# A change to a kernel

A Trainium2 kernel in raw Bass. Each change is traced through the code before it is run; then its result is given, and at the end why.

## The inputs

The reference program's inputs, by name, type and shape:

~~~text
L0_attn_x: float32 [8, 512, 256]
L0_attn_W_Q: float32 [16, 128, 256]
L0_attn_W_K: float32 [16, 128, 256]
L0_attn_W_V: float32 [16, 128, 256]
L0_attn_W_O: float32 [16, 256, 128]
L0_ffn_w_router: float32 [256, 128]
L0_ffn_w_gate: float32 [256, 1024]
L0_ffn_w_up: float32 [256, 1024]
L0_ffn_w_down: float32 [128, 256]
L0_ffn_amplitudes: float32 [128, 8, 2]
L0_ffn_expert_scale: float32 [128]
L0_ffn_shared_w_gate: float32 [256, 256]
L0_ffn_shared_w_up: float32 [256, 256]
L0_ffn_shared_w_down: float32 [256, 256]
L0_c: float32 [8, 256]
L0_wmod: float32 [256, 1536]
L1_attn_norm1_w: float32 [256]
L1_attn_wq: float32 [256, 128]
L1_attn_wk: float32 [256, 128]
L1_attn_wv: float32 [256, 256]
L1_attn_gk_w1: float32 [256, 16]
L1_attn_gk_w2: float32 [16, 128]
L1_attn_gk_b: float32 [128]
L1_attn_wg: float32 [256, 256]
L1_attn_gnorm_w: float32 [32]
L1_attn_wo: float32 [256, 256]
L1_attn_ffn_norm_w: float32 [256]
L1_attn_w_gate: float32 [256, 704]
L1_attn_w_up: float32 [256, 704]
L1_attn_w_down: float32 [704, 256]
L1_ffn_w_gate: float32 [256, 1024]
L1_ffn_w_up: float32 [256, 1024]
L1_ffn_w_down: float32 [1024, 256]
L1_c: float32 [8, 256]
L1_wmod: float32 [256, 1536]
~~~

## The kernel

This version passes the check below. Parts that the changes do not touch are left out, as marked.

~~~python
from contextlib import ExitStack
import concourse.bass as bass
from concourse import mybir
ALU = mybir.AluOpType
ACT = mybir.ActivationFunctionType
AX = mybir.AxisListType
F32 = mybir.dt.float32
F32R = mybir.dt.float32r
BF16 = mybir.dt.bfloat16
I32 = mybir.dt.int32
P = 128
B, S, D = 8, 512, 256
TILES = S // P
KD = D // P
NH, DH = 16, 128
PAIRS = NH // 2
LN_EPS = 1e-5
MODS = 6
SA, CA, GA, SB, CB, GB = range(MODS)
MASKED = -1.0e30
ROOT_MAGIC = 1597463007.0
class Signal:
    def __init__(self, sem, per, credit=0):
        self.sem, self.per, self.credit = sem, per, credit
    def done(self, r):
        return self.after(r, self.per)
    def after(self, r, k):
        return r * self.per + (self.credit + k)
    def before(self, r, k, back=1):
        return r * self.per + (self.credit + k - back * self.per)
def wait_on(eng, sem, value):
    eng.wait_ge(sem, value)
class Apart:
    passed = None
def wait_apart(eng, sem, value):
    eng.wait_ge(sem, value)
    eng.sem_inc(Apart.passed, 1)
def products(nc, out, still, moving, start, stop, **kw):
    nc.tensor.matmul(out, still[0], moving[0], start=start, stop=False, **kw)
    nc.tensor.matmul(out, still[0], moving[1], start=False, stop=False, **kw)
    return nc.tensor.matmul(out, still[1], moving[0], start=False, stop=stop, **kw)
def low(nc, out, whole, high):
    return nc.vector.tensor_tensor(out, whole, high.bitcast(F32), ALU.subtract)
class Alloc:
    def __init__(self, nc, ctx, prefix):
        self.nc, self.ctx, self.prefix, self.sems = nc, ctx, prefix, []
    def sb(self, name, shape, dt=F32):
        return self.ctx.enter_context(self.nc.sbuf_tensor(f"{self.prefix}_{name}", shape, dt))
    def ps(self, name, shape, dt=F32):
        return self.ctx.enter_context(self.nc.psum_tensor(f"{self.prefix}_{name}", shape, dt))
    def sem(self, name):
        self.sems.append(self.ctx.enter_context(self.nc.semaphore(f"{self.prefix}_{name}")))
        return self.sems[-1]
    def begin(self):
        self.body = ExitStack()
        return self.body.enter_context(self.nc.Block())
    def end(self):
        self.body.close()
        with self.nc.Block() as block:
            @block.sync
            def _(sp):
                for s in self.sems:
                    sp.sem_clear(s)
    def counted(self, name, per, credit=0):
        return Signal(self.sem(name), per, credit)
def modulation_stage(nc, io, keep):
    with ExitStack() as ctx:
        m = Alloc(nc, ctx, "mod")
        c_in = m.sb("c_in", [P, 2, KD, B])
        c_act = m.sb("c_act", [P, 2, KD, B])
        wmod = m.sb("wmod", [P, 2, KD, MODS * D])
# ... lines 72 to 80 stand in the diff
        cols_done = m.sem("cols_done")
        rows_done = m.sem("rows_done")
        rows_copied = m.sem("rows_copied")
        chain = m.sem("chain")
        rows_final = m.sem("rows_final")
        stored = m.sem("stored")
        block = m.begin()
# ... lines 88 to 98 stand in the diff
        def _(pool):
            nc.gpsimd.memset(keep["ident"][:], 0.0).then_inc(zeroed, 1)
            nc.gpsimd.memset(keep["causal"][:], 0.0).then_inc(zeroed, 1)
            pool.wait_ge(zeroed, 2)
            nc.gpsimd.affine_select(out=keep["ident"][:], in_=keep["ident"][:], compare_op=ALU.not_equal, fill=1.0,
                                    base=0, pattern=[[-1, P]], channel_multiplier=1).then_inc(consts_made, 1)
            last = keep["causal"][:, S - P:S]
            nc.gpsimd.affine_select(out=last, in_=last, compare_op=ALU.is_ge, fill=MASKED,
# ... lines 107 to 160 stand in the diff
        last = nc.vector.bn_stats(stats[:, t, :], x[:, t, :])
    link(last, wait_apart)
    for t in range(TILES):
        last = nc.vector.bn_aggr(mv[:, t, :], stats[:, t, :])
    link(last)
    return nc.vector.tensor_scalar(var_eps[:], mv[:, :, 1], LN_EPS, None, ALU.add)
def refine_root(nc, link, var_eps, tmp, rstd):
    link(nc.vector.tensor_tensor(tmp[:], rstd[:], rstd[:], ALU.mult))
    link(nc.vector.scalar_tensor_tensor(tmp[:], tmp[:], -0.5, var_eps[:], ALU.mult, ALU.mult))
    link(nc.vector.scalar_tensor_tensor(rstd[:], tmp[:], 1.5, rstd[:], ALU.add, ALU.mult))
def root_by_halving(nc, link, var_eps, tmp, rstd):
    link(nc.vector.tensor_scalar(rstd[:].bitcast(I32), var_eps[:].bitcast(I32), -0.5, ROOT_MAGIC, ALU.mult, ALU.add))
    for _ in range(3):
        refine_root(nc, link, var_eps, tmp, rstd)
def norm_rows(nc, x, xn, mv, rstd):
    for t in range(TILES):
        last = nc.vector.tensor_scalar(xn[:, t, :], x[:, t, :], mv[:, t, 0:1], rstd[:, t:t + 1],
                                       ALU.subtract, ALU.mult)
    return last
def transpose_rows(nc, out, xn, ident):
    for k in range(KD):
        for t in range(TILES):
            mm = nc.tensor.transpose(out[:, k, t * P:(t + 1) * P], xn[:, t, k * P:(k + 1) * P], ident[:])
    return mm
def attention_stage(nc, io, keep):
    scale = DH ** -0.5
    off = [P * (i * (i + 1) // 2) for i in range(TILES + 1)]
    pt_off = [0, 512, 896, 1152]
    pt_bank = [(0, 0), (1, 0), (2, 0), (2, 256)]
    pt_groups = [(0, 0, 512), (1, 512, 896), (2, 896, 1280)]
    s_place = [(0, 0), (0, P), (1, 0), (2, 0)]
    ident = keep["ident"]
    with ExitStack() as ctx:
        m = Alloc(nc, ctx, "att")
        w_qk = m.sb("w_qk", [P, NH, 4, KD * P], F32R)
        w_v = [m.sb(f"w_v{i}", [P, PAIRS, KD, 2 * DH], F32R) for i in "hl"]
        w_o = [m.sb(f"w_o{i}", [P, NH, D], F32R) for i in "hl"]
        raw = m.sb("raw", [P, 4, 512])
        staged = m.sb("staged", [P, 2, 4, KD * P], F32R)
        x_in = m.sb("x_in", [P, TILES, D])
        x_res = m.sb("x_res", [P, TILES, D])
        whole_hT = m.sb("whole_hT", [P, KD, S])
        gate = m.sb("gate", [P, D])
        hT = [m.sb(f"hT{i}", [P, KD, S], F32R) for i in "hl"]
        qkT = [m.sb(f"qkT{i}", [P, 2, S], F32R) for i in "hl"]
        v = [m.sb(f"v{i}", [P, TILES, 2 * DH], F32R) for i in "hl"]
        probs = m.sb("probs", [P, off[TILES]])
        probs_t = [m.sb(f"probs_t{i}", [P, off[TILES]], F32R) for i in "hl"]
        zT = [m.sb(f"zT{i}", [P, S], F32R) for i in "hl"]
        stats = m.sb("stats", [P, TILES, 6])
        mv = m.sb("mv", [P, TILES, 2])
        rstd = m.sb("rstd", [P, TILES])
        var_eps = m.sb("var_eps", [P, TILES])
        root_tmp = m.sb("root_tmp", [P, TILES])
        neg_top = m.sb("neg_top", [P, TILES])
        total = m.sb("total", [P, TILES])
        inv_total = m.sb("inv_total", [P, TILES])
        proj = m.ps("proj", [P, 2, 512])
        work = m.ps("work", [P, 3, 512])
        z_ps = m.ps("z_ps", [P, 512])
        o_ps = m.ps("o_ps", [P, TILES, D])
        x_loaded = m.counted("x_loaded", 16)
        res_loaded = m.counted("res_loaded", 32)
        raw_loaded = keep["raw_loaded"]
        w_high = m.counted("w_high", 4)
        w_split = m.counted("w_split", 4)
        stage_loaded = [m.counted(f"stage_loaded{a}", 16) for a in range(2)]
        link_n = m.counted("link_n", 13)
        o_used = m.counted("o_used", 1)
        link_h = m.counted("link_h", 1)
        ln_done = m.counted("ln_done", 1)
        ht_in_psum = m.counted("ht_in_psum", KD)
        ht_whole = m.counted("ht_whole", KD)
        ht_high = m.counted("ht_high", KD)
        ht_ready = m.counted("ht_ready", KD)
        qk_done = m.counted("qk_done", 2, credit=4)
        qk_high = m.counted("qk_high", 2)
        qk_low = m.counted("qk_low", 2)
        v_done = m.counted("v_done", 2)
        v_high = m.counted("v_high", 2)
# ... lines 241 to 256 left out
        def batches(eng, batch):
            batch(0, True)
            with eng.Fori(1, B - 1) as b:
                batch(b, True)
            batch(B - 1, False)
# ... lines 262 to 267 left out
        def _(sp):
# ... lines 269 to 293 left out
            with sp.Fori(1, B - 1) as b:
                batch(b, False, False)
            batch(B - 1, False, True)
            sp.wait_ge(y_done.sem, y_done.done(B - 1))
            sp.dma_start(tokens(io["x1"], B - 1), y).then_inc(y_stored.sem, 16)
            sp.wait_ge(y_stored.sem, y_stored.done(B - 1))
# ... lines 300 to 333 left out
        def _(pe):
            def transpose_x():
                for k in range(KD):
                    for t in range(TILES):
                        mm = nc.tensor.transpose(proj[:, k, t * P:(t + 1) * P], x_in[:, t, k * P:(k + 1) * P], ident[:])
                    mm.then_inc(ht_in_psum.sem, 1)
            def project_qk(r, a, v_before=None):
                pe.wait_ge(stage_loaded[a].sem, stage_loaded[a].after(r, 16))
                for w in range(2):
                    if v_before is not None:
                        pe.wait_ge(v_low.sem, v_low.after(v_before, w + 1))
                    for k in range(KD):
                        at = slice(k * P, (k + 1) * P)
# ... lines 347 to 349 left out
            def project_v(r, p, first):
                pe.wait_ge(w_split.sem, w_split.after(p, 4))
                for t in range(TILES):
                    if t % 2 == 0 and not first:
                        pe.wait_ge(qk_low.sem, qk_low.after(r * 2 + 1, t // 2 + 1))
                    for k in range(KD):
                        at = slice(t * P, (t + 1) * P)
# ... lines 357 to 361 left out
            def scores(g):
                pe.wait_ge(qk_low.sem, qk_low.after(g, 2))
                for i in range(TILES):
# ... lines 365 to 367 left out
                    at = slice(i * P, (i + 1) * P)
                    keys = slice(0, (i + 1) * P)
# ... lines 370 to 373 left out
            def transpose_probs(g):
                pe.wait_ge(probs_ready.sem, probs_ready.after(g, 1))
                for j in range(TILES):
                    bank, col = pt_bank[j]
                    for i in range(j, TILES):
                        c = col + (i - j) * P
                        mm = nc.tensor.transpose(work[:, bank, c:c + P], probs[:, off[i] + j * P:off[i] + (j + 1) * P], ident[:])
                    if j != 2:
                        mm.then_inc(pt_done.sem, 1)
            def times_v(g, r, a):
                pe.wait_ge(v_low.sem, v_low.after(r, 2))
                pe.wait_ge(pt_low.sem, pt_low.after(g, 3))
                for j in range(TILES):
                    at = slice(pt_off[j], pt_off[j] + S - j * P)
                    head = slice(a * DH, (a + 1) * DH)
# ... lines 389 to 391 left out
            def project_out(g, h, first):
                pe.wait_ge(z_low.sem, z_low.after(g, 1))
                for t in range(TILES):
                    at = slice(t * P, (t + 1) * P)
# ... lines 396 to 443 left out
        def _(act):
            def modulate(b):
                for k in range(KD):
                    mod = [keep["mod"][:, 0, n * KD + k, bass.ds(b, 1)] for n in (CA, SA)]
                    act.wait_ge(ht_in_psum.sem, ht_in_psum.after(b, k + 1))
                    nc.scalar.activation(whole_hT[:, k, :], proj[:, k, :], ACT.Identity, bias=mod[1], scale=mod[0]).then_inc(ht_whole.sem, 1)
# ... lines 450 to 493 left out
        def _(dve):
# ... lines 495 to 523 left out
            def pair(b, p, place):
                r = b * PAIRS + p
                start = place == "first" and isinstance(b, int) and b == 0
                for a in range(2):
                    g = r * 2 + a
                    for i in range(TILES):
# ... lines 530 to 533 left out
                        nc.vector.tensor_tensor_reduce(
                            out=probs[:, off[i]:off[i + 1]], in0=work[:, bank, col:col + n], in1=keep["causal"][:, S - n:S],
                            scale=-scale, scalar=3.0e38, op0=ALU.add, op1=ALU.min, accum_out=neg_top[:, i:i + 1]).then_inc(top_ready.sem, 1)
# ... lines 537 to 558 left out
            def add_residual(b):
# ... lines 560 to 566 left out
                nc.vector.tensor_tensor(y, y, x_res[:], ALU.add).then_inc(y_done.sem, 1)
# ... lines 568 to 587 left out
class SplitWeights:
    def __init__(self, nc, m, io, entries, raw):
        self.nc, self.io, self.entries, self.raw = nc, io, entries, raw
        self.at = {}
        n = 0
        for name, width in entries:
            self.at[name] = slice(n, n + width)
            n += width
        self.halves = [m.sb(f"weights{i}", [P, n], F32R) for i in "hl"]
        self.loaded = [m.sem(f"{name}_loaded") for name, _ in entries]
        self.high = m.sem("weights_high")
        self.ready = m.sem("weights_ready")
    def load(self, sp):
        for (name, _), sem in zip(self.entries, self.loaded):
            sp.dma_start(self.raw[:, self.at[name]], self.io[name]).then_inc(sem, 16)
    def split(self, dve):
        for n, (name, _) in enumerate(self.entries):
            at = self.at[name]
            dve.wait_ge(self.loaded[n], 16)
# ... lines 607 to 614 left out
def in_batches(eng, body):
    body(0, 0, True, False)
    with eng.Fori(0, B // 2 - 1) as i:
        body(i * 2 + 1, 1, False, False)
        body(i * 2 + 2, 0, False, False)
    body(B - 1, 1, False, True)
class NormedInput:
    def __init__(self, nc, m, io, keep, source, layer, scale, shift, ps, ps_free):
        self.nc, self.io, self.keep, self.source = nc, io, keep, source
        self.layer, self.scale, self.shift, self.ps, self.ps_free = layer, scale, shift, ps, ps_free
# ... lines 625 to 651 left out
        def link(ins, wait=wait_on):
# ... lines 653 to 659 left out
    def transpose(self, pe, b):
        pe.wait_ge(self.normed.sem, self.normed.after(b, 1))
        self.ps_free(pe, b)
        transpose_rows(self.nc, self.ps, self.xn, self.keep["ident"]).then_inc(self.in_psum.sem, 1)
    def modulate(self, act, b):
        act.wait_ge(self.in_psum.sem, self.in_psum.after(b, 1))
        for k in range(KD):
            mod = [self.keep["mod"][:, self.layer, n * KD + k, bass.ds(b, 1)] for n in (self.scale, self.shift)]
            last = self.nc.scalar.activation(self.whole_hT[:, k, :], self.ps[:, k, :], ACT.Identity, bias=mod[1], scale=mod[0])
# ... lines 669 to 674 left out
def moe_stage(nc, io, keep):
# ... lines 676 to 680 left out
    with ExitStack() as ctx:
# ... lines 682 to 708 left out
        gu = m.ps("gu", [P, 2, 2, 512])
        route_ps = m.ps("route_ps", [P, 512])
        mixed_ps = m.ps("mixed_ps", [P, 512])
        o_ps = m.ps("o_ps", [P, TILES, D])
# ... lines 713 to 743 left out
        xin = NormedInput(nc, m, io, keep, "x1", 0, CB, SB, o_ps[:].rearrange("p t d -> p (t d)").rearrange("p (k s) -> p k s", k=KD), lambda pe, b: None)
        block = m.begin()
        @block.sync
        def _(sp):
# ... lines 748 to 763 left out
            store(B - 1)
            sp.wait_ge(y_stored.sem, y_stored.after(B - 1, 16))
        @block.gpsimd
        def _(pool):
            def body(b, q, first, last):
                for t in range(TILES):
# ... lines 770 to 774 left out
                    nc.gpsimd.tensor_tensor(tree[:], base[:, s, 0:half], base[:, s, half:wide], ALU.add).then_inc(link_p.sem, 1)
                    pool.wait_ge(link_p.sem, link_p.after(n, 1))
                    nc.gpsimd.tensor_tensor(tree[:, 0:half // 2], tree[:, 0:half // 2], tree[:, half // 2:half], ALU.add).then_inc(link_p.sem, 1)
                    pool.wait_ge(link_p.sem, link_p.after(n, 2))
                    pool.wait_ge(mt_done.sem, mt_done.after(b, t - 1))
                    nc.gpsimd.tensor_tensor(mixed[:, s], tree[:, 0:inner], tree[:, inner:2 * inner], ALU.add).then_inc(mixed_done.sem, 1)
            in_batches(pool, body)
        @block.tensor
        def _(pe):
            def gate_up(b, t, q, c):
# ... lines 785 to 788 left out
                for g, name in enumerate(("ex_gate", "ex_up")):
                    for k in range(KD):
                        at = slice(t * P, (t + 1) * P)
# ... lines 792 to 795 left out
            def route(b, q):
                pe.wait_ge(xin.ready.sem, xin.ready.after(b, 1))
                for t in range(TILES):
                    for k in range(KD):
                        at = slice(t * P, (t + 1) * P)
# ... lines 801 to 803 left out
            def turn_routes(b):
                pe.wait_ge(routed.sem, routed.after(b, 1))
                for t in range(TILES):
                    mm = nc.tensor.transpose(route_ps[:, t * P:(t + 1) * P], rest[:, t, 0:experts], keep["ident"][:])
# ... lines 808 to 823 left out
            def turn_mixed(b, t):
                pe.wait_ge(mixed_done.sem, mixed_done.after(b * TILES + t, 1))
                nc.tensor.transpose(mixed_ps[:, t * P:(t + 1) * P], mixed[:, t % 2], keep["ident"][:]).then_inc(mt_done.sem, 1)
            def down(b):
                pe.wait_ge(mt_low.sem, mt_low.after(b, 1))
                pe.wait_ge(sh_low.sem, sh_low.after(b, 1))
                for t in range(TILES):
                    at = slice(t * P, (t + 1) * P)
# ... lines 832 to 869 left out
            turn_mixed(B - 1, TILES - 1)
            down(B - 1)
        @block.scalar
        def _(act):
# ... lines 874 to 917 left out
            mixed_high(B - 1)
        @block.vector
        def _(dve):
# ... lines 921 to 924 left out
            def route_weights(b, link):
# ... lines 926 to 934 left out
                link(nc.vector.tensor_reduce(best_sum[:], best[:, :, 0:top], AX.X, ALU.add), wait_apart)
# ... lines 936 to 938 left out
                link(nc.vector.tensor_scalar(best_sum[:], best_sum[:], 1e-8, None, ALU.add))
# ... lines 940 to 957 left out
            def residual(b):
# ... lines 959 to 961 left out
                rows = xin.gate_row[:].to_broadcast([P, TILES, D])
                nc.vector.tensor_tensor(y[:], o_ps[:], rows, ALU.mult).then_inc(link_y.sem, 1)
                dve.wait_ge(link_y.sem, link_y.after(b, 1))
                nc.vector.tensor_tensor(y[:], y[:], xin.residual[:], ALU.add).then_inc(y_done.sem, 1)
# ... lines 966 to 972 left out
            def body(b, q, first, last):
                link, count = linker(b + 1)
                for t in range(TILES):
# ... lines 976 to 984 left out
                    for c in range(2):
                        at = slice(c * 512, (c + 1) * 512)
# ... lines 987 to 1016 left out
            link(nc.vector.tensor_tensor(mix[:], amp[:, :, 0], amp[:, :, 1], ALU.add))
            link(nc.vector.tensor_reduce(mix_sum[:], mix[:], AX.X, ALU.add))
            link(nc.vector.tensor_scalar(mix_sum[:], mix_sum[:], 1e-8, None, ALU.add))
# ... lines 1020 to 1027 left out
            mixed_low(B - 1)
            residual(B - 1)
# ... lines 1030 to 1036 left out
def gla_stage(nc, io, keep):
# ... lines 1038 to 1044 left out
    with ExitStack() as ctx:
# ... lines 1046 to 1057 left out
        one = m.sb("one", [P, 1])
        class Lane:
            def __init__(self, q):
# ... lines 1061 to 1063 left out
                self.rows = m.sb(n + "rows", [P, 2, D])
# ... lines 1065 to 1086 left out
                self.X = m.ps(n + "X", [P, 2, 512])
                self.Y = m.ps(n + "Y", [P, 2, 512])
# ... lines 1089 to 1154 left out
        ident = keep["ident"]
        def rounds(eng, body):
            with eng.Fori(0, B // 2 - 1) as i:
                body(i, True)
            body(B // 2 - 1, False)
        @block.sync
        def _(sp):
# ... lines 1162 to 1166 left out
            def load_input(ln, i):
                sp.dma_start(ln.pre[:], tokens("x2", i, ln)).then_inc(ln.pre_loaded.sem, 16)
                sp.dma_start(ln.rows[:], io["mod_rows"][1, bass.ds(i * 2 + ln.q, 1), 0:2 * D].rearrange("o (r d) -> o r d", r=2).to_broadcast([P, 2, D])
# ... lines 1170 to 1191 left out
            for ln in lanes:
                sp.wait_ge(ln.y_stored.sem, ln.y_stored.done(B // 2 - 1))
        @block.gpsimd
        def _(pool):
            for t in (own_head, state_mask, tri, carry, one):
# ... lines 1197 to 1199 left out
            for t, pattern in ((own_head[:], [[-hk, heads]]), (state_mask[:].rearrange("p (h n) -> p h n", h=heads), [[-hk, heads], [0, hv]])):
                nc.gpsimd.affine_select(out=t, in_=t, compare_op=ALU.is_ge, fill=0.0, base=0, pattern=pattern,
                                        channel_multiplier=1).then_inc(masks_made, 1)
            pool.wait_ge(masks_made, 3)
            for t, pattern in ((own_head[:], [[hk, heads]]), (state_mask[:].rearrange("p (h n) -> p h n", h=heads), [[hk, heads], [0, hv]])):
                nc.gpsimd.affine_select(out=t, in_=t, compare_op=ALU.is_ge, fill=0.0, base=hk - 1, pattern=pattern,
                                        channel_multiplier=-1).then_inc(masks_made, 1)
            for n in range(2):
                t = tri[n * chunk:(n + 1) * chunk, :]
                pool.wait_ge(masks_made, 5 + n)
                nc.gpsimd.affine_select(out=t, in_=t, compare_op=ALU.is_ge, fill=0.0, base=0, pattern=[[1, chunk]],
# ... lines 1211 to 1213 left out
            def spread_queries(ln, i, t):
# ... lines 1215 to 1218 left out
                for c in range(2):
                    at = slice(t * P + c * chunk, t * P + (c + 1) * chunk)
# ... lines 1221 to 1233 left out
            def last_sum(ln, i):
# ... lines 1235 to 1239 left out
                nc.gpsimd.tensor_tensor(ln.t1[:], ln.t1[:], ln.x[:], ALU.add).then_inc(ln.y_done.sem, 1)
# ... lines 1241 to 1253 left out
        def _(pe):
            def turn(ln, src):
                return transpose_rows(nc, ln.X, src, ident)
# ... lines 1257 to 1274 left out
            def values_gates(ln, i, t):
# ... lines 1276 to 1279 left out
                at = slice(t * P, (t + 1) * P)
# ... lines 1281 to 1284 left out
            def keys_by_token(ln, i):
                pe.wait_ge(ln.qk_used.sem, ln.qk_used.done(i))
                pe.wait_ge(ln.vg_used.sem, ln.vg_used.done(i))
                for t in range(TILES):
                    mm = nc.tensor.transpose(ln.X[:, 0, t * P:(t + 1) * P], ln.kd[:, t * P:(t + 1) * P], ident[:])
                mm.then_inc(ln.kd_done.sem, 1)
            def chunk_products(ln, i, t):
# ... lines 1292 to 1296 left out
                for c in range(2):
                    at = slice(t * P + c * chunk, t * P + (c + 1) * chunk)
# ... lines 1299 to 1301 left out
            def state_updates(ln, i, n):
# ... lines 1303 to 1306 left out
                for c in range(4 * n, min(4 * n + 4, chunks - 1)):
                    at = slice((c % 2) * chunk, (c % 2 + 1) * chunk)
                    mm = nc.tensor.matmul(ln.Yt[:, (c % 2) * 2 + c // 2 % 2, :], ln.kd_tok[at, c // 2, :], ln.v[at, c // 2, :], start=True, stop=True)
                mm.then_inc(ln.u_done.sem, 1)
            def outputs(ln, i):
                pe.wait_ge(ln.state_done.sem, ln.state_done.done(i))
                pe.wait_ge(ln.a_used.sem, ln.a_used.done(i))
                for c in range(chunks):
                    t = c // 2
                    at = slice((c % 2) * chunk, (c % 2 + 1) * chunk)
# ... lines 1317 to 1322 left out
            def project_out(ln, i):
                pe.wait_ge(ln.ot_ready.sem, ln.ot_ready.done(i))
                for t in range(TILES):
                    at = slice(t * P, (t + 1) * P)
# ... lines 1327 to 1341 left out
            def down(ln, i, c):
                pe.wait_ge(ln.fl_done.sem, ln.fl_done.after(i, c + 1))
                for t in range(TILES):
                    at = slice(t * P, (t + 1) * P)
# ... lines 1346 to 1395 left out
        def _(act):
# ... lines 1397 to 1417 left out
            def decay_lns(ln, i):
                act.wait_ge(ln.alink.sem, ln.alink.done(i))
                nc.scalar.activation(ln.enb, ln.enb, ACT.Ln, bias=one[:]).then_inc(ln.zl_done.sem, 1)
# ... lines 1421 to 1440 left out
            def activate(ln, i, c):
                act.wait_ge(ln.gu_done.sem, ln.gu_done.after(i, c + 1))
                at = slice((c % 2) * 512, (c % 2 + 1) * 512)
# ... lines 1444 to 1485 left out
        def _(dve):
# ... lines 1487 to 1496 left out
            def modulate(ln, i, link):
                link(norm_rows(nc, ln.pre, ln.pre, ln.mv, ln_root.root[:, ln.q]))
                link(nc.vector.tensor_tensor(ln.pre[:], ln.pre[:], ln.rows[:, 1:2, :].to_broadcast([P, TILES, D]), ALU.mult))
                nc.vector.tensor_tensor(ln.pre[:], ln.pre[:], ln.rows[:, 0:1, :].to_broadcast([P, TILES, D]), ALU.add).then_inc(ln.h0_done.sem, 1)
# ... lines 1501 to 1504 left out
            class Front:
# ... lines 1506 to 1509 left out
                def normalise(self):
                    for ln, (link, _) in zip(lanes, self.links):
                        ins = norm(ln, self.i, link)
                    self.root_links[0](ins)
                def modulate(self):
                    ln_root.solve(self.root_links[0])
                    for ln, (link, _) in zip(lanes, self.links):
                        modulate(ln, self.i, link)
                def root_norm(self):
                    for ln in lanes:
                        dve.wait_ge(ln.sq1.sem, ln.sq1.done(self.i))
                        ins = nc.vector.tensor_scalar(rms1_root.v[:, ln.q], ln.sq[:], 1.0 / D, rms_eps, ALU.mult, ALU.add)
# ... lines 1522 to 1533 left out
            def decay_sums(ln, i, link):
                dve.wait_ge(ln.abs_done.sem, ln.abs_done.done(i))
                nc.vector.tensor_scalar(ln.g, ln.X[:, 1, :], low_bias[:, 0:1], 0.0, ALU.add, ALU.min).then_inc(ln.min_done.sem, 1)
# ... lines 1537 to 1539 left out
                link(nc.vector.tensor_tensor_scan(ln.bs, carry[:], ln.g, 0.0, ALU.mult, ALU.add))
# ... lines 1541 to 1566 left out
            def states(ln, i, link, c):
                if c == 1:
                    dve.wait_ge(ln.u_used.sem, ln.u_used.after(i, 2))
                ins = nc.vector.scalar_tensor_tensor(ln.state[:, c + 1, :], ln.state[:, c, :], ln.ebl[:, c:c + 1],
                                                     ln.state[:, c + 1, :], ALU.mult, ALU.add)
# ... lines 1572 to 1575 left out
            def head_sums(ln, i, link):
                dve.wait_ge(ln.sq2.sem, ln.sq2.done(i))
                link(nc.vector.tensor_reduce(head_root.tmp[:, ln.q], ln.t2[:].rearrange("p (a v) -> p a v", v=hv), AX.X, ALU.add))
                return nc.vector.tensor_scalar(head_root.v[:, ln.q], head_root.tmp[:, ln.q], 1.0 / hv, rms_eps, ALU.mult, ALU.add)
# ... lines 1580 to 1591 left out
            def add_out(ln, i):
                dve.wait_ge(ln.wo_done.sem, ln.wo_done.done(i))
                nc.vector.tensor_tensor(ln.h0[:], ln.Yt, ln.pre[:], ALU.add).then_inc(ln.x1_done.sem, 1)
            def hidden(ln, i, c):
# ... lines 1596 to 1600 left out
                at = slice((c % 2) * 512, (c % 2 + 1) * 512)
                nc.vector.tensor_tensor(ln.t1[:].rearrange("p t d -> p (t d)")[:, at], ln.t2[:, at], ln.X[:, 1, :], ALU.mult).then_inc(ln.f_done.sem, 1)
            def sum_up(ln, i):
                dve.wait_ge(ln.down_done.sem, ln.down_done.done(i))
                dve.wait_ge(ln.fl_done.sem, ln.fl_done.done(i))
                nc.vector.tensor_tensor(ln.t1[:], ln.Yt, ln.h0[:], ALU.add).then_inc(ln.sum_done.sem, 1)
# ... lines 1607 to 1616 left out
            def body(i, more):
# ... lines 1618 to 1650 left out
                for ln in lanes:
                    dve.wait_ge(ln.sq3.sem, ln.sq3.done(i))
                    ins = nc.vector.tensor_scalar(rms2_root.v[:, ln.q], ln.sq[:], 1.0 / D, rms_eps, ALU.mult, ALU.add)
# ... lines 1654 to 1677 left out
def sparse_ffn_stage(nc, io, keep):
# ... lines 1679 to 1682 left out
    with ExitStack() as ctx:
# ... lines 1684 to 1697 left out
        gu = m.ps("gu", [P, 2, 2, 512])
        tp = m.ps("tp", [P, 2, 512])
        o_ps = m.ps("o_ps", [P, TILES, D])
# ... lines 1701 to 1715 left out
        xin = NormedInput(nc, m, io, keep, "x3", 1, CB, SB, tp, lambda pe, b: None)
        block = m.begin()
        @block.sync
        def _(sp):
# ... lines 1720 to 1738 left out
            store(B - 1)
            sp.wait_ge(y_stored.sem, y_stored.after(B - 1, 16))
# ... lines 1741 to 1756 left out
        def _(pe):
            def gate_up(n, t, q, c):
                pe.wait_ge(hid_done.sem, hid_done.before(n, c + 1))
                for g, name in enumerate(("sp_gate", "sp_up")):
                    for k in range(KD):
                        at = slice(t * P, (t + 1) * P)
# ... lines 1763 to 1766 left out
            def turn_kept(n):
                pe.wait_ge(kept_done.sem, kept_done.after(n, 1))
                for c in range(2):
                    for j in range(4):
                        at = (c * 4 + j) * P
                        mm = nc.tensor.transpose(tp[:, c, j * P:(j + 1) * P], kept[:, at:at + P], keep["ident"][:])
# ... lines 1773 to 1801 left out
            for n in range(B * TILES, B * TILES + 3):
                down(n - 3, (n - 3) % TILES)
                if n - 2 < B * TILES:
                    turn_kept(n - 2)
        @block.scalar
        def _(act):
# ... lines 1808 to 1831 left out
            for n in range(B * TILES - 2, B * TILES):
                kept_high(n)
        @block.vector
        def _(dve):
            def hidden(n, c, t):
                dve.wait_ge(silu_done.sem, silu_done.after(n, c + 1))
                at = slice(c * 512, (c + 1) * 512)
                nc.vector.tensor_tensor(hid[:, t, at], silu[:, t % 2, at], gu[:, c, 1, :], ALU.mult).then_inc(hid_done.sem, 1)
            def kept_low(n):
                for c in range(2):
                    dve.wait_ge(kt_high.sem, kt_high.after(n, c + 1))
                    at = slice(c * 4, (c + 1) * 4)
                    low(nc, keptT[1][:, at, :], tp[:, c, :].rearrange("p (j n) -> p j n", j=4), keptT[0][:, at, :]).then_inc(kt_low.sem, 1)
            def choose(n, t):
                dve.wait_ge(compared.sem, compared.after(n, 1))
                nc.vector.tensor_scalar(wins[:], lead[:, t % 2], 0.0, None, ALU.is_ge).then_inc(looked.sem, 1)
                dve.wait_ge(looked.sem, looked.after(n, 1))
                x, y_, z = (wins[:, i] for i in range(3))
                nc.vector.tensor_tensor(sums[:, 0:2, :], y_, z, ALU.add)
                nc.vector.tensor_tensor(sums[:, 2, :], y_[:, 0, :], z[:, 1, :], ALU.add)
                nc.vector.scalar_tensor_tensor(sums[:, 3, :], y_[:, 1, :], -1.0, z[:, 0, :], ALU.mult, ALU.subtract).then_inc(link_t.sem, 1)
                dve.wait_ge(link_t.sem, link_t.after(n, 1))
                nc.vector.scalar_tensor_tensor(margin[:, 0, :], sums[:, 0, :], -2.0, x[:, 0, :], ALU.add, ALU.add)
                nc.vector.scalar_tensor_tensor(margin[:, 1, :], sums[:, 1, :], -1.0, x[:, 0, :], ALU.add, ALU.subtract)
                nc.vector.tensor_tensor(margin[:, 2, :], x[:, 1, :], sums[:, 2, :], ALU.subtract)
                nc.vector.scalar_tensor_tensor(margin[:, 3, :], sums[:, 3, :], 1.0, x[:, 1, :], ALU.add, ALU.subtract).then_inc(link_t.sem, 1)
                dve.wait_ge(link_t.sem, link_t.after(n, 2))
                nc.vector.scalar_tensor_tensor(kept[:].rearrange("p (g e) -> p e g", e=4), margin[:], 0.0,
                                               hid[:, t, :].rearrange("p (g e) -> p e g", e=4), ALU.is_ge, ALU.mult).then_inc(kept_done.sem, 1)
            def residual(b):
# ... lines 1862 to 1864 left out
                rows = xin.gate_row[:].to_broadcast([P, TILES, D])
                nc.vector.tensor_tensor(y[:], o_ps[:], rows, ALU.mult).then_inc(link_y.sem, 1)
                dve.wait_ge(link_y.sem, link_y.after(b, 1))
                nc.vector.tensor_tensor(y[:], y[:], xin.residual[:], ALU.add).then_inc(y_done.sem, 1)
# ... lines 1869 to 1887 left out
            for n in range(B * TILES - 2, B * TILES):
                choose(n, n % TILES)
                kept_low(n)
            residual(B - 1)
        m.end()
def build(nc, io, stages="full"):
    with ExitStack() as ctx:
        k = Alloc(nc, ctx, "keep")
        keep = {"ident": k.sb("ident", [P, P]), "causal": k.sb("causal", [P, S]),
                "mod": k.sb("mod", [P, 2, MODS * KD, B])}
        Apart.passed = k.sem("passed")
        keep["raw_loaded"] = [k.counted(f"raw_loaded{n}", 16) for n in range(4)]
        modulation_stage(nc, io, keep)
        if stages in ("full", "a"):
            attention_stage(nc, io, keep)
        if stages in ("full", "b"):
            moe_stage(nc, io, keep)
        if stages in ("full", "c"):
            gla_stage(nc, io, keep)
        if stages in ("full", "d"):
            sparse_ffn_stage(nc, io, keep)
def layout(i):
    import numpy as np
    f = {}
    f["x"] = i["L0_attn_x"].reshape(B * S, D)
# ... lines 1913 to 1917 left out
    for l in range(2):
        f[f"c{l}"] = i[f"L{l}_c"].T.reshape(KD, P, B).transpose(1, 0, 2).reshape(P, KD * B)
        f[f"wmod{l}"] = i[f"L{l}_wmod"]
    def rows(w):
        return w.reshape(-1, P, w.shape[1]).transpose(1, 0, 2).reshape(P, -1)
    for n in ("gate", "up", "down"):
        f[f"sp_{n}"] = rows(i[f"L1_ffn_w_{n}"])
        f[f"ex_{n}"] = rows(i[f"L0_ffn_w_{n}"])
        f[f"sh_{n}"] = rows(i[f"L0_ffn_shared_w_{n}"])
    f["g_q"], f["g_k"], f["g_o"] = (rows(i[f"L1_attn_w{n}"]) for n in "qko")
    f["g_vg"] = rows(np.concatenate([i["L1_attn_wv"], i["L1_attn_wg"]], axis=1))
    wide = 768
    for n in ("gate", "up"):
        f[f"g_{n}"] = rows(np.pad(i[f"L1_attn_w_{n}"], ((0, 0), (0, wide - 704))))
    f["g_down"] = rows(np.pad(i["L1_attn_w_down"], ((0, wide - 704), (0, 0))))
    f["gk_w1"] = rows(i["L1_attn_gk_w1"]).reshape(P, KD, 16)
# ... lines 1934 to 1937 left out
    f["router"] = rows(i["L0_ffn_w_router"])
# ... lines 1939 to 1941 left out
def declare(nc, arrays):
    io = {n: nc.dram_tensor(f"in_{n}_dram", a.shape, F32, kind="ExternalInput").ap() for n, a in arrays.items()}
    for n in ("x1", "x2", "x3"):
        io[n] = nc.dram_tensor(n, (B * S, D), F32, kind="Internal").ap()
    io["mod_rows"] = nc.dram_tensor("scratch_mod_rows", (2, B, MODS * D), F32, kind="Internal").ap()
    io["out"] = nc.dram_tensor("out_0_dram", (B, S, D), F32, kind="ExternalOutput").ap()
# ... lines 1948 to 1955 left out
    io, outs = declare(nc, arrays)
# ... lines 1957 to 1959 left out
~~~

## The check

Each version is built for the chip and then run in the instruction-level simulator with its race detector on. The run must end, and the outputs must be finite and agree with the reference within bounds. A version can fail by a data race, a semaphore race, a deadlock, NaN or inf, wrong values, a read of memory that it has not written, or a refusal by the build. The simulator fills memory that was never written with NaN and refuses most reads of bytes that still belong to an earlier tile. The race detector takes semaphore waits and drains, with what follows from them, as order. Queue order serves between TensorE's matmuls and transposes, except in the row-tile case below; on another engine it does not order a compute instruction's write after an earlier compute instruction's read, whatever the distance. It also counts as data races, when nothing orders them, two engines on one PSUM bank and 32-partition quadrant, reads included; two matmuls from different row tiles of one tiling mode into one bank and quadrant; and two Pool instructions in which different Q7 cores both read or both write the same 16 partitions, the cores being counted from each operand's start partition. A wait on an engine's compute instruction covers its earlier compute instructions. Most reads of SBUF or PSUM bytes last written under another tensor's name are refused, padding included.

## Change 1, to the kernel above

~~~diff
--- before.py
+++ after.py
@@ -72,9 +72,12 @@
         rows = m.sb("rows", [B, 2, MODS * D])
         gates = m.sb("gates", [B, 2, 2, D])
         signs = m.sb("signs", [B, 2, 2, D])
-        col_ps = m.ps("col_ps", [P, 2, MODS * KD, B])
-        row_ps = m.ps("row_ps", [B, MODS * D])
-        loaded = m.sem("loaded")
+        col_banks = m.ps("col_ps", [P, 2, 512])
+        col_ps = [col_banks[:, l, 0:MODS * KD * B].rearrange("p (n b) -> p n b", b=B) for l in range(2)]
+        row_ps = m.ps("row_ps", [B, 2, MODS * D])
+        pieces = [slice(n, n + 512) for n in range(0, MODS * D, 512)]
+        c_loaded = m.sem("c_loaded")
+        w_loaded = [[m.sem(f"w_loaded{l}{n}") for n in range(len(pieces))] for l in range(2)]
         zeroed = m.sem("zeroed")
         consts_made = m.sem("consts_made")
         c_ready = m.sem("c_ready")
@@ -88,11 +91,12 @@
         @block.sync
         def _(sp):
             for l in range(2):
-                sp.dma_start(c_in[:, l], io[f"c{l}"].rearrange("p (k b) -> p k b", k=KD)).then_inc(loaded, 16)
+                sp.dma_start(c_in[:, l], io[f"c{l}"].rearrange("p (k b) -> p k b", k=KD)).then_inc(c_loaded, 16)
             for l in range(2):
-                sp.dma_start(wmod[:, l], io[f"wmod{l}"].rearrange("(k p) n -> p k n", p=P)).then_inc(loaded, 16)
-            sp.wait_ge(rows_final, 1)
+                for at, sem in zip(pieces, w_loaded[l]):
+                    sp.dma_start(wmod[:, l, :, at], io[f"wmod{l}"][:, at].rearrange("(k p) n -> p k n", p=P)).then_inc(sem, 16)
             for l in range(2):
+                sp.wait_ge(rows_final, l + 1)
                 sp.dma_start(io["mod_rows"][l], rows[:, l]).then_inc(stored, 16)
             sp.wait_ge(stored, 32)
         @block.gpsimd
@@ -107,54 +111,45 @@
                                     base=0, pattern=[[-1, P]], channel_multiplier=1).then_inc(consts_made, 1)
         @block.scalar
         def _(act):
-            act.wait_ge(loaded, 64)
+            act.wait_ge(c_loaded, 32)
             nc.scalar.activation(c_act[:], c_in[:], ACT.Silu).then_inc(c_ready, 1)
         @block.tensor
         def _(pe):
             pe.wait_ge(c_ready, 1)
             for l in range(2):
-                for n in range(MODS * KD):
+                for at, sem in zip(pieces, w_loaded[l]):
+                    pe.wait_ge(sem, 16)
                     for k in range(KD):
-                        mm = nc.tensor.matmul(col_ps[:, l, n, :], wmod[:, l, k, n * P:(n + 1) * P], c_act[:, l, k, :],
-                                              start=(k == 0), stop=(k == KD - 1))
-            mm.then_inc(cols_done, 1)
-            for l in range(2):
-                if l:
-                    pe.wait_ge(rows_copied, l)
-                for n in range(0, MODS * D, 512):
-                    for k in range(KD):
-                        mm = nc.tensor.matmul(row_ps[:, n:n + 512], c_act[:, l, k, :], wmod[:, l, k, n:n + 512],
+                        mm = nc.tensor.matmul(row_ps[:, l, at], c_act[:, l, k, :], wmod[:, l, k, at],
                                               start=(k == 0), stop=(k == KD - 1))
                 mm.then_inc(rows_done, 1)
+            pe.wait_ge(consts_made, 2)
+            for l in range(2):
+                pe.wait_ge(rows_final, l + 1)
+                for n in (SA, CA, SB, CB):
+                    for k in range(KD):
+                        at = slice(n * D + k * P, n * D + (k + 1) * P)
+                        mm = nc.tensor.transpose(col_ps[l][:, n * KD + k, :], rows[:, l, at], keep["ident"][0:B, 0:B])
+                mm.then_inc(cols_done, 1)
         @block.vector
         def _(dve):
-            dve.wait_ge(cols_done, 1)
-            nc.vector.tensor_copy(keep["mod"][:], col_ps[:]).then_inc(chain, 1)
-            dve.wait_ge(chain, 1)
-            for l in range(2):
-                for n in (CA, CB):
-                    one_plus = keep["mod"][:, l, n * KD:(n + 1) * KD, :]
-                    last = nc.vector.tensor_scalar(one_plus, one_plus, 1.0, None, ALU.add)
             for l in range(2):
                 dve.wait_ge(rows_done, l + 1)
-                nc.vector.tensor_copy(rows[:, l], row_ps[:]).then_inc(rows_copied, 1)
-            dve.wait_ge(rows_copied, 2)
+                nc.vector.tensor_copy(rows[:, l], row_ps[:, l]).then_inc(rows_copied, 1)
+                dve.wait_ge(rows_copied, l + 1)
+                g = rows[:, l].rearrange("b (h m d) -> b h m d", h=2, m=3)
+                nc.vector.tensor_scalar(signs[:, l], g[:, :, 2, :], 0.0, 2.0, ALU.is_ge, ALU.mult)
+                nc.vector.scalar_tensor_tensor(gates[:, l], g[:, :, 2, :], -1.0, g[:, :, 2, :], ALU.mult, ALU.max)
+                nc.vector.tensor_scalar(g[:, :, 1, :], g[:, :, 1, :], 1.0, None, ALU.add).then_inc(chain, 1)
+                dve.wait_ge(chain, 2 * l + 1)
+                nc.vector.tensor_scalar(gates[:, l], gates[:, l], 0.25, None, ALU.max).then_inc(chain, 1)
+                dve.wait_ge(chain, 2 * l + 2)
+                nc.vector.scalar_tensor_tensor(g[:, :, 2, :], signs[:, l], -1.0, gates[:, l], ALU.add, ALU.mult).then_inc(rows_final, 1)
             for l in range(2):
-                g = rows[:, l].rearrange("b (h m d) -> b h m d", h=2, m=3)[:, :, 2, :]
-                last = nc.vector.tensor_scalar(signs[:, l], g, 0.0, 2.0, ALU.is_ge, ALU.mult)
-                for h in range(2):
-                    nc.vector.scalar_tensor_tensor(gates[:, l, h], g[:, h], -1.0, g[:, h], ALU.mult, ALU.max)
-                one = rows[:, l, CA * D:(CA + 1) * D]
-                last = nc.vector.tensor_scalar(one, one, 1.0, None, ALU.add)
-            last.then_inc(chain, 1)
-            dve.wait_ge(chain, 2)
-            nc.vector.tensor_scalar(gates[:], gates[:], 0.25, None, ALU.max).then_inc(chain, 1)
-            dve.wait_ge(chain, 3)
-            for l in range(2):
-                g = rows[:, l].rearrange("b (h m d) -> b h m d", h=2, m=3)[:, :, 2, :]
-                for h in range(2):
-                    last = nc.vector.scalar_tensor_tensor(g[:, h], signs[:, l, h], -1.0, gates[:, l, h], ALU.add, ALU.mult)
-            last.then_inc(rows_final, 1)
+                dve.wait_ge(cols_done, l + 1)
+                for n in (SA, SB):
+                    at = slice(n * KD, (n + 2) * KD)
+                    nc.vector.tensor_copy(keep["mod"][:, l, at, :], col_ps[l][:, at, :])
         m.end()
 def moments_of_rows(nc, link, x, stats, mv, var_eps):
     for t in range(TILES):
~~~

### Trace

1. Hunks in order.
- Allocation: `col_ps` becomes two views, one per bank, of `col_banks` [128, 2, 512]. `row_ps` grows to [8, 2, 1536]. `pieces` gives three 512-column slices. `loaded` becomes `c_loaded` and six `w_loaded` semaphores.
- Sync: six weight loads, and one store per layer behind `rows_final`, `l + 1`.
- Scalar: waits for 32 on `c_loaded`.
- TensorE: the column matmuls go, row products use one region per layer, and 16 transposes of `rows` fill `col_ps`.
- VectorE: one chain per layer on `rows`, `signs` and `gates`, then copies into `keep["mod"]`.

2. Does PSUM fit, and does each product stay in one bank? `col_banks` takes 2*512*4 = 4096 bytes, two banks. `row_ps` takes 2*1536*4 = 12288 bytes, six banks. The sum is 16384 bytes, the full 8 banks. `build` holds only SBUF and semaphores in `keep`. With `col_banks` first, `row_ps` starts at byte 4096, and layer 1 starts 6144 bytes later, also a bank boundary. Each 512-column piece is exactly one bank.

3. Loads. Piece 1 of layer 0 writes `wmod[:, 0, :, 512:1024]` from the same DRAM columns, viewed as [128, 2, 512]. Partitions stay in dimension 0 and the last dimension is contiguous. Its own semaphore reaches 16 before `pe.wait_ge(sem, 16)` opens. The two `c_in` loads share `c_loaded`, but the wait asks for 32, the full total, so a partial mixture cannot satisfy it. The same holds for `stored` and 32. The Trainium skill's DMA page says only the full increment means landed data, and these waits ask for that.

4. Row products. For l=0, pieces 0, 512 and 1024 each run k=0 with start and k=1 with stop. They have separate banks, so no start clears another open group. `rows_done` becomes 1 after layer 0 and 2 after layer 1. VectorE may copy layer 0 from banks 2 to 4 while TensorE writes layer 1 in banks 5 to 7. The removed `rows_copied` wait on TensorE protected a shared `row_ps`; the second region replaces it.

5. Is the VectorE chain ordered? For l=0 the copy raises `rows_copied` to 1 and the wait asks for 1. Then `signs`, `gates` and the in-place `+ 1.0` use disjoint outputs; their inputs are finished copies. The last raises `chain` to 1, and the wait on it covers the two earlier ones. The clamp of `gates[:, 0]` raises `chain` to 2, awaited before the final product overwrites `g[:, :, 2, :]`. That wait also orders the overwrite after both earlier reads. For l=1 the values are 3 and 4: `2 * l + 1` and `2 * l + 2`. Every `chain` increment follows a wait on its predecessor. The second `rows_final` comes behind waits that cover the first.

6. Are the values unchanged? The view splits each row into h=2, m=3: (SA, CA, GA), then (SB, CB, GB). Index 1 is CA and CB, so both get one plus, once. The old row form added one to CA only. Does a row reader of CB notice? The printed GLA load reads `0:2 * D`, SA and CA. Other row loads are left out; the column readers use `n * KD + k` of `keep["mod"]`, where the old code also added one to CB. The printed lines reveal no harmed row reader. For the gate, (2 or 0, minus 1) times max(abs(g), 0.25) equals the old form.

7. Operand shapes. `signs[:, l]`, `gates[:, l]` and `g[:, :, 2, :]` are all [8, 2, 256], the latter with a middle step of 768. `kept` uses `scalar_tensor_tensor` with comparable three-dimensional strided views. All operands of these operations are in SBUF and start at partition 0.

8. Transposes. For SA, k=0, input `rows[:, l, 0:128]` is [8, 128], identity is [8, 8] and output is [128, 8], `col_ps[l][:, 0, :]`. For CB with CB=4 and k=1, the input is columns 1152 to 1279 and the output index is 9. Feature and partition agree. All operands are fp32. `rows_final` makes the input complete, including the earlier `+ 1.0`.
Is the identity ready? Its select raises `consts_made` once and the causal select once more; `pe.wait_ge(consts_made, 2)` needs both.

9. Column evacuation. `cols_done` is 1 after eight transposes into bank 0. VectorE then reads bank 0 while TensorE writes bank 1 for l=1, so the engines do not meet in a bank. SA gives indices 0 to 3, SB gives 6 to 9: exactly the 16 written column slots over two layers. GA slots 4, 5 and GB slots 10, 11 are never written, neither in `col_ps` nor in `keep["mod"]`. Does anyone read them? Attention reads CA and SA; `NormedInput` is built with CB and SB, and modulates only these. Gates are read as rows: `xin.gate_row`. No printed read touches the gaps.

10. The last `tensor_copy` calls carry no increment. Does the next stage read `keep["mod"]` too early? Before the change `consts_made` was incremented and awaited nowhere, although attention reads `ident` on TensorE without a semaphore of that stage. The close of the block in `m.end()` must therefore order finished engine work before the following block, whose sync code also clears semaphores. The same boundary orders these copies, and the reuse of their PSUM banks. The Trainium skill does not say how that boundary is made; the dependence already existed.

11. Can the waits form a cycle? TensorE issues both layers' row products before waiting on `rows_final`. VectorE finishes both row chains before waiting on `cols_done`. Sync's loads precede its stores. The order runs loads, products, chains, transposes, copies, with no edge back.

12. Weighing: no fault is found. The riskiest new access is VectorE reading `col_ps[0]` while TensorE transposes layer 1; the separate banks in `col_banks[:, l, ...]` close it, with `cols_done`. What remains is an unseen reader of GA or GB columns or of the CB row, for which no printed line speaks. The forecast is a pass.

Verdict before the run: it passes the check (chance of passing: 88 in 100).

### Result

The version passed the check.

## Why change 1 passed

A near version failed with a data race:

~~~text
PsumBankConflict: PSUM bank conflict (core 0): PE WRITE(mod_col_ps) and the earlier DVE READ(mod_col_ps) both use PSUM bank 0, partitions 0-31, and nothing orders them: the earlier instruction is DVE instruction #14 and engine PE is only synchronized with DVE instructions through #12.
Prior Instruction I-144 : DVE TensorCopy out=[dt.float32@keep_mod_set+48:[[192, 128], [1, 32]]] in=[dt.float32@mod_col_ps_set+48:[[192, 128], [1, 32]]] 
[cut]
~~~

From that version to this one:

~~~diff
--- before.py
+++ after.py
@@ -73,5 +73,6 @@
         gates = m.sb("gates", [B, 2, 2, D])
         signs = m.sb("signs", [B, 2, 2, D])
-        col_ps = m.ps("col_ps", [P, 2, MODS * KD, B])
+        col_banks = m.ps("col_ps", [P, 2, 512])
+        col_ps = [col_banks[:, l, 0:MODS * KD * B].rearrange("p (n b) -> p n b", b=B) for l in range(2)]
         row_ps = m.ps("row_ps", [B, 2, MODS * D])
         pieces = [slice(n, n + 512) for n in range(0, MODS * D, 512)]
@@ -129,5 +130,5 @@
                     for k in range(KD):
                         at = slice(n * D + k * P, n * D + (k + 1) * P)
-                        mm = nc.tensor.transpose(col_ps[:, l, n * KD + k, :], rows[:, l, at], keep["ident"][0:B, 0:B])
+                        mm = nc.tensor.transpose(col_ps[l][:, n * KD + k, :], rows[:, l, at], keep["ident"][0:B, 0:B])
                 mm.then_inc(cols_done, 1)
         @block.vector
@@ -149,5 +150,5 @@
                 for n in (SA, SB):
                     at = slice(n * KD, (n + 2) * KD)
-                    nc.vector.tensor_copy(keep["mod"][:, l, at, :], col_ps[:, l, at, :])
+                    nc.vector.tensor_copy(keep["mod"][:, l, at, :], col_ps[l][:, at, :])
         m.end()
 def moments_of_rows(nc, link, x, stats, mv, var_eps):
~~~

The place most likely to break is `cols_done`. It lets VectorE copy layer 0's columns while TensorE transposes layer 1, and no wait holds TensorE back until those copies end. TensorE only waits for `rows_final`, whose second increment is VectorE's twelfth instruction (six per layer). The two copies of layer 0 are the thirteenth and fourteenth.

The near version declared `col_ps` as `[P, 2, MODS * KD, B]`: 2*12*8 = 192 fp32, 768 bytes, so both layers lay in one 2 KiB bank. Its message names a PE write against DVE instruction #14, a read at element offset 48, which is layer 0's SB copy (6*8), with PE synchronised only through #12.

`col_banks = m.ps("col_ps", [P, 2, 512])` gives each layer 2048 bytes, and `col_ps[l]` keeps layer 0 in bank 0 and layer 1 in bank 1. The two engines still overlap in time, but never in one bank. The deciding rule is in the check and in the Trainium skill's PSUM page: two engines on one bank and quadrant must be ordered, even at different addresses. `row_ps` fills the other six banks, three per layer, so copying layer 0's rows beside layer 1's products is safe too.

On a chip. No chip run of this version is shown, and a pass in the simulator leaves that open.

The trace in hindsight. The forecast was right. Step 9 decided it: `cols_done` is 1 after the first eight transposes, VectorE then reads bank 0 while TensorE writes bank 1. Step 2's sizes support this, and step 12 names the same access as the riskiest. 

Step 6 on readers of the CB row and step 9 on readers of the GA and GB columns rested partly on left-out lines; step 10 rested on a stage boundary whose ordering is not printed. The simulator's pass settles these doubts for the check: no such use was refused, raced or pushed the outputs out of bounds.

To carry over. When a change lets one engine drain part of a PSUM tensor while TensorE fills the next part, compute the bank of each part. Disjoint columns inside one 2 KiB bank and 32-partition quadrant still need a wait between the engines, while separate banks do not.
